# A change to a kernel

A Trainium2 kernel in raw Bass. Each change is traced through the code before it is run; then its result is given, and at the end why.

## The inputs

From the reference program:

~~~python
kernel_name = 'mk_rec_standalone_d1_rec_r8_705aee'
_drawn_inputs = setup_inputs
def setup_inputs(seed: int=0):
    np.random.seed(seed)
    _w = jnp.asarray
    def _rec_inputs():
        import jax
        import jax.numpy as jnp
        _rk = jax.random.key(seed)
        r_input = jax.random.randint(jax.random.fold_in(_rk, 1), (512, 200), 23, 149997, jnp.int32)
        return r_input
    r_input = _rec_inputs()
    def _L0_rec_setup():
        import jax, jax.numpy as jnp
        import numpy as np
        NTOKEN = 18750
        NINP = 64
        NHID = 2 * NINP
        NEDGE = 300000
        B, L = (64, 200)
        def gcn_conv(x, W, b, src, dst, n):
            h = x @ W
            deg = jnp.zeros((n,), h.dtype).at[dst].add(1.0) + 1.0
            dinv = jax.lax.rsqrt(deg)
            norm = dinv[src] * dinv[dst]
            agg = jax.ops.segment_sum(h[src] * norm[:, None], dst, num_segments=n)
            return agg + h * (dinv * dinv)[:, None] + b
        key = jax.random.key(seed)
        ks = jax.random.split(key, 8)
        def xavier(k, shape):
            scale = (2.0 / (shape[0] + shape[1])) ** 0.5
            return scale * jax.random.normal(k, shape, jnp.float32)
        emb = xavier(ks[0], (NTOKEN, NINP)).at[0].set(0.0)
        W1 = xavier(ks[1], (NINP, NHID))
        b1 = jnp.zeros((NHID,), jnp.float32)
        W2 = xavier(ks[2], (NHID, NINP))
        b2 = jnp.zeros((NINP,), jnp.float32)
        edge_index = jax.random.randint(ks[3], (2, NEDGE), 0, NTOKEN, dtype=jnp.int32).astype(jnp.int64)
        inp = jax.random.randint(ks[4], (B, L), 0, NTOKEN, dtype=jnp.int32).astype(jnp.int64)
        input_timestamp = jax.random.randint(ks[5], (B, L), 0, 37500, dtype=jnp.int32).astype(jnp.int64)
        return {'emb': emb, 'W1': W1, 'b1': b1, 'W2': W2, 'b2': b2, 'input': inp, 'input_timestamp': input_timestamp, 'edge_index': edge_index}
    _L0_rec_all = _L0_rec_setup()
    _L0_rec_in = {k: v for k, v in _L0_rec_all.items() if k in ('emb', 'W1', 'b1', 'W2', 'b2', 'input_timestamp', 'edge_index')}
    del _L0_rec_all
    return {'r_input': r_input, 'L0_rec_emb': _L0_rec_in['emb'], 'L0_rec_W1': _L0_rec_in['W1'], 'L0_rec_b1': _L0_rec_in['b1'], 'L0_rec_W2': _L0_rec_in['W2'], 'L0_rec_b2': _L0_rec_in['b2'], 'L0_rec_input_timestamp': _L0_rec_in['input_timestamp'], 'L0_rec_edge_index': _L0_rec_in['edge_index']}
def setup_inputs(seed=0):
    import zlib
    import numpy as np
    out = dict(_drawn_inputs(seed))
    spreads = {'L0_rec_b1': (0.0, 0.1), 'L0_rec_b2': (0.0, 0.1)}
    factors = {'L0_rec_emb': 8.0, 'L0_rec_W1': 8.0}
    for name, (base, spread) in spreads.items():
        noise = np.random.default_rng([zlib.crc32(name.encode()), seed]).standard_normal(out[name].shape)
        drawn = base * np.exp(spread * noise) if base else spread * noise
        out[name] = jnp.asarray(drawn.astype(out[name].dtype))
    for name, factor in factors.items():
        out[name] = (out[name] * factor).astype(out[name].dtype)
    return out
~~~

## The kernel

This version passes the check below. Parts that the changes do not touch are left out, as marked.

~~~python
from contextlib import ExitStack
import concourse.bass as bass
from concourse import mybir
ALU = mybir.AluOpType
ACT = mybir.ActivationFunctionType
AX = mybir.AxisListType
F32 = mybir.dt.float32
BF16 = mybir.dt.bfloat16
I32 = mybir.dt.int32
I16 = mybir.dt.int16
P = 128
NODES, F, HID, EDGES = 18750, 64, 128, 300000
# ... lines 13 to 15 left out
LAST = NODES - 1
# ... lines 17 to 19 left out
RCOLS = -(-RT // ROUND) * ROUND
FILL = 25
BLOCKS = -(-NODES // P)
BB = 8
NBATCH = 19
PADB = BB * NBATCH
FULLB = NODES // P
TAIL = NODES - FULLB * P
PARTS = 3
ROW = PARTS * F
ARENA = 260 * ROW
CHUNKS, SB = 5, 16
COLS = (1 << SB) // P
ALL = CHUNKS * COLS
# ... lines 34 to 41 left out
HH = 8
TT = 4
HALVES = EC // HH
HU = 6
SUP, SPE, ST = 4, 24, 68
ZB0 = SPE * SUP
ZB = BLOCKS - ZB0
ZT, ZLAST = 18, 10
# ... lines 50 to 53 left out
TQ = -(-PT // P)
BT = 4
FBS = BLOCKS - SUP + 1
FBMAX = (FBS * FBS - 1) * ((1 << 15) + 1)
SBT = ST // BT
NB = SPE * SBT
NPAIR = NB // 2
# ... lines 61 to 63 left out
def gcn_program(nc, r_input, emb, w1, b1, w2, b2, edges, out):
# ... lines 65 to 71 stand in the diff
        def sb(name, shape, dt):
            return ctx.enter_context(nc.sbuf_tensor(name, shape, dt))
        def sem(name):
            return ctx.enter_context(nc.semaphore(name))
        arena = sb("arena", [P, ARENA], BF16)
        xtab = arena[:, 0:PADB * ROW]
        xtab4 = xtab.rearrange("p (b a f) -> p b a f", a=PARTS, f=F)
        acc = arena[:, PADB * ROW:PADB * ROW + 2 * PADB * F].bitcast(F32)
        acc3 = acc.rearrange("p (b f) -> p b f", f=F)
# ... lines 81 to 90 left out
        rel = temp[:, ALL + 2 * TQ * P:ALL + 2 * TQ * P + TQ * P // 2].bitcast(I16)
# ... lines 92 to 107 left out
        grow = steps_oh[:, :, 0:BT * ROW]
        dwin = oh[:, :, :].rearrange("p h e -> p (h e)")[:, 0:2 * BT * SUP * P].rearrange("p (s t e) -> p s t e", s=2, t=BT)
# ... lines 110 to 115 stand in the diff
        sidx = sb("sidx", [P, DT], I32)
        free = res[:, :, :].rearrange("p n f -> p (n f)")
# ... lines 118 to 127 left out
        ends_i = sb("ends_i", [P, TQ], I32)
        ends_h = sb("ends_h", [P, TQ], BF16)
        ends_f = sb("ends_f", [P, TQ], F32)
# ... lines 131 to 138 stand in the diff
        diff = sb("diff", [P, P], F32)
        stepsum = sb("stepsum", [P, PADB], F32)
        colf = sb("colf", [P, P], F32)
        rowf = sb("rowf", [P, 1], F32)
        ident = sb("ident", [P, P], F32)
# ... lines 144 to 149 stand in the diff
        w1t = sb("w1t", [HID, P], F32)
# ... lines 151 to 153 left out
        b2r = sb("b2r", [P, F], F32)
        w12 = sb("w12", [P, P], F32)
        c12 = sb("c12", [P, F], F32)
# ... lines 157 to 170 left out
        lrow = sb("lrow", [P, F], F32)
        fill = zring[:, :, :].rearrange("p u f -> p (u f)")[:, 0:2 * FILL * F].bitcast(F32)
# ... lines 173 to 179 left out
        psum = [ctx.enter_context(nc.psum_tensor(f"ps{i}", [P, 512], F32)) for i in range(8)]
        pg = psum[0:2]
        py = [psum[2:4], psum[4:6]]
        pz = psum[6:8]
        emb_in = sem("emb_in")
# ... lines 185 to 197 left out
        root = sem("root")
# ... lines 199 to 205 stand in the diff
        turned = sem("turned")
        ev_dve = sem("ev_dve")
        ev_act = sem("ev_act")
        key_out = sem("key_out")
        sources_ready = sem("sources_ready")
        rel_ready = sem("rel_ready")
        rel_out = sem("rel_out")
        ends_ready = sem("ends_ready")
        bc = sem("bc")
        sorted_ready = sem("sorted_ready")
        srow_in = [sem(f"srow_in{s}") for s in range(2)]
        s_ready = sem("s_ready")
        gmm = sem("gmm")
        evac = sem("evac")
        d_ready = sem("d_ready")
        ymm = sem("ymm")
        y_evac = sem("y_evac")
        gathered = [sem(f"gathered{u}") for u in range(ZT)]
        zmm = sem("zmm")
        z_evac = sem("z_evac")
# ... lines 226 to 233 left out
        x_mm = sem("x_mm")
# ... lines 235 to 252 stand in the diff
        out_idx = sem("out_idx")
# ... lines 254 to 256 left out
        block = ctx.enter_context(nc.Block())
# ... lines 258 to 264 stand in the diff
        for k in range(1, SB + 1):
# ... lines 266 to 300 left out
        final, spare = cur, other
        SORT_STEPS = done
# ... lines 303 to 306 left out
        EV = [(sum(t[2] for t, d in zip(turns[:n], BY_DVE) if d), sum(t[2] for t, d in zip(turns[:n], BY_DVE) if not d))
              for n in range(len(turns) + 1)]
# ... lines 309 to 314 stand in the diff
            return x.rearrange("p (b f) -> p b f", f=F)
# ... lines 316 to 324 left out
        def _(sp):
            for n, side in ((1, dst_raw), (0, src_raw)):
                sp.dma_start(side[:, 0:EFULL], edges[n][0:EFULL * P].rearrange("(p j) -> p j", p=P)).then_inc(edge_in, 16)
            sp.dma_start(w1s[:, :], w1).then_inc(w_in, 16)
            sp.dma_start(w2s[:, :], w2).then_inc(w_in, 16)
            sp.dma_start(b1s[:, :], b1.rearrange("(h a) -> h a", a=1)).then_inc(w_in, 16)
            sp.dma_start(b2r[:, :], b2.rearrange("(a f) -> a f", a=1).to_broadcast([P, F])).then_inc(w_in, 16)
            sp.dma_start(req[:, :], r_input.rearrange("a b -> (a b)").rearrange("(p t) -> p t", p=P)).then_inc(req_in, 16)
            sp.wait_ge(const, 1)
            for n, side in ((1, dst_raw), (0, src_raw)):
                sp.dma_start(side[0:EREST, EFULL:EFULL + 1],
# ... lines 336 to 368 stand in the diff
            sp.wait_ge(filled, 16)
        @block.gpsimd
        def _(pool):
# ... lines 372 to 377 left out
            for k in range(SB):
# ... lines 379 to 384 left out
                pool.iota(dst, pattern=[d for d in pattern if d[1] > 1], base=0, channel_multiplier=0,
# ... lines 386 to 411 stand in the diff
                    many = pool.value_load(flag[0:1, 0:1], min_val=0, max_val=1)
                with pool.If(many >= 1):
                    pool.wait_ge(x_begin, layer + 1)
                    pool.dma_start(k_a, saved).then_inc(x_keys, 16)
                    with pool.Fori(0, ALL) as t:
# ... lines 417 to 431 stand in the diff
                for q in range(QG):
# ... lines 433 to 438 left out
                for q in range(QG):
                    with pool.If(most > r * ROUND + q * OG):
                        pool.wait_ge(got[q], (r + 1) * (16 * OG))
                        pool.sem_inc(held, 1)
# ... lines 443 to 447 left out
                for q in range(QG):
                    with pool.If(most > r * ROUND + q * OG):
                        pool.wait_ge(put[q], (r + 1) * (16 * OG))
                        pool.sem_inc(held, 1)
                pool.sem_inc(round_done, 1)
        @block.scalar
        def _(act):
            act.wait_ge(nlo_ready, 1)
            act.activation(first_sign[:, :], nlo[:, 0:1], ACT.Sign)
            with act.Fori(0, HALVES // HU) as i:
                for s in range(HU // 3):
# ... lines 459 to 461 left out
                                                   bias=nlo[:, bass.ds(i * (HU * HH) + ((3 * s + 2) * HH + t), 1)])
# ... lines 463 to 482 stand in the diff
                    if what != "from_l":
                        for c in range(turns[n_turn][2]):
                            to = dst[:, c * COLS:(c + 1) * COLS]
                            if k == SB + 1 and c == 4:
                                to = k_e[:, :]
                            if k == SB + 3 and c:
                                to = turns[n_turn][1][:, c * COLS:(c + 1) * COLS]
# ... lines 490 to 514 stand in the diff
                act.wait_ge(picked, 1)
# ... lines 516 to 518 left out
        def _(pe):
            visits = Count(pe, "pe_visits")
            pe.sem_inc(hist_mm, HFREE)
            pe.sem_inc(ymm, FREE)
            pe.sem_inc(zmm, ZT)
            pe.wait_ge(const, 2)
            pe.wait_ge(w_in, 64)
            pe.transpose(psum[6][:, 0:F], w1s[:, :], ident[0:F, 0:F]).then_inc(setup_mm, 1)
# ... lines 527 to 529 left out
            def count_half(bank, h, n, steps=None):
                blk = oh[:, h, P * HH:(P + BLOCKS) * HH].rearrange("p (s j t) -> p s j t", s=HH // TT, t=TT)
# ... lines 532 to 537 left out
                mm.then_inc(hist_mm, 1)
            def count_end(bank):
                pe.matmul(bank[:, 0:BLOCKS], ones[:, :], zero[:, :], start=False, stop=True).then_inc(counted, 1)
# ... lines 541 to 555 left out
            pe.wait_ge(deg_steps, 1)
# ... lines 557 to 562 stand in the diff
                    pe.wait_ge(ev_dve, EV[n][0])
                if EV[n][1]:
                    pe.wait_ge(ev_act, EV[n][1])
                for c in range(units):
                    for q in range(COLS // P):
                        mm = pe.transpose(psum[c][:, q * P:(q + 1) * P],
                                          src[:, c * COLS + q * P:c * COLS + (q + 1) * P], ident[:, :])
                    mm.then_inc(turned, 1)
# ... lines 571 to 576 stand in the diff
                for q in range(4 * c, min(4 * c + 4, TQ)):
                    mm = pe.transpose(psum[c][:, (q - 4 * c) * P:(q - 4 * c + 1) * P], final[:, q * P:(q + 1) * P], ident[:, :])
                mm.then_inc(turned, 1)
            pe.wait_ge(ends_ready, 1)
            for c in range(4):
                for q in range(4 * c, min(4 * c + 4, TQ)):
                    mm = pe.matmul(psum[4 + c][:, (q - 4 * c) * P:(q - 4 * c + 1) * P], ends_h[:, q:q + 1].to_broadcast([P, P]),
                                   ident_h[:, :], start=True, stop=True)
                mm.then_inc(bc, 1)
            pe.wait_ge(ends_ready, 2)
            pe.matmul(psum[0][:, 0:1], ones[:, :], bad_h[:, :], start=True, stop=True).then_inc(bc, 1)
            pe.wait_ge(sorted_ready, 1)
# ... lines 589 to 595 stand in the diff
                        fbp[0:1, j:j + 2], engines=[pe.engine], min_val=0, max_val=FBMAX,
                        skip_runtime_bounds_check_because="every field holds a clamped block number")[1]
                def gather(j, t, k):
# ... lines 599 to 602 left out
                    mm = pe.matmul(pg[t // 2][:, t % 2 * ROW:(t % 2 + 1) * ROW], s_oh[:, j // 2 % 2, k, e:e + P],
                                   arena[:, bass.ds(fb * ROW + k * ROW, ROW)], start=(k == 0), stop=(k == SUP - 1))
                    if t % 2 and k == SUP - 1:
                        mm.then_inc(gmm, 1)
# ... lines 607 to 610 left out
                def z_tiles(j):
                    for n in z_range(j):
                        blk, u = n // ZT, n % ZT
# ... lines 614 to 631 left out
                for j in range(NB):
# ... lines 633 to 638 left out
                    for t in range(BT):
                        if t % 2 == 0:
                            pe.wait_ge(evac, 2 * layer * NB + 2 * j + t // 2 + 1 + FREE)
# ... lines 642 to 645 left out
                with pe.If(many >= 1):
                    with pe.Fori(0, ALL) as t:
                        pe.wait_ge(x_idx, t + (layer * ALL + 1))
                        pe.transpose(psum[7][0:1, 0:P], xdsf[:, 0:1], ident[:, :]).then_inc(x_tr, 1)
                        pe.wait_ge(x_ends, t + (layer * ALL + 1))
                        pe.sem_inc(held, 1)
                        s = pe.value_load(xspan[0:1, 0:1], min_val=0, max_val=PADB - 1)
                        pe.wait_ge(x_got[layer], t * 16 + 16)
                        pe.sem_inc(held, 1)
                        with pe.Fori(0, s + 1) as j:
                            visits.add()
                            pe.wait_ge(x_oh, visits.value())
                            for a in range(PARTS):
                                mm = pe.matmul(psum[6][:, 0:F], xoh, zring[:, 0, a * F:(a + 1) * F],
                                               start=(a == 0), stop=(a == PARTS - 1))
# ... lines 661 to 687 stand in the diff
            chain = Count(dve, "dve_chain")
            blk_reg = dve.alloc_register("dve_block")
            at = [0]
# ... lines 691 to 693 left out
            def link(ins):
                at[0] += 1
                ins.then_inc(step, 1)
                dve.wait_ge(step, at[0])
            def one_hots(lane_of, block_of, half, h, n):
                dve.wait_ge(hist_mm, n)
                both = ((oh[:, h, 0:P * HH], lane_of, P), (oh[:, h, P * HH:(P + BLOCKS) * HH], block_of, BLOCKS))
                for o, d, m in both[0 if lane_of is not None else 1:]:
                    dve.tensor_tensor(o.rearrange("p (s j t) -> p s j t", s=HH // TT, t=TT),
                                      iorep[:, 0:m, :].unsqueeze(1).to_broadcast([P, HH // TT, m, TT]),
                                      d[:, bass.ds(half * HH, HH)].rearrange("p (s t) -> p s t", t=TT).unsqueeze(2)
                                      .to_broadcast([P, HH // TT, m, TT]), ALU.is_equal).then_inc(hist_oh, 1)
            dve.sem_inc(s_ready, FREE)
# ... lines 707 to 813 left out
            link(dve.tensor_tensor(nwt[:, :], dinv[:, :], dinv[:, :], ALU.mult))
            link(dve.tensor_tensor(nwt[:, :], nwt[:, :], deg[:, :], ALU.mult))
            link(dve.tensor_scalar(nwt[:, :], nwt[:, :], -0.5, 1.5, ALU.mult, ALU.add))
# ... lines 817 to 824 stand in the diff
                if n == 0:
# ... lines 826 to 834 left out
                elif n == 2:
# ... lines 836 to 839 left out
                    dve.sem_inc(counts_in, 1)
# ... lines 841 to 928 left out
            dve.wait_ge(step, at[0])
# ... lines 930 to 935 left out
            dve.sem_inc(sorted_ready, 1)
            more = dve.value_load(nmore_i[0:1, 0:1], min_val=1, max_val=MORE)
            with dve.Fori(0, more) as r:
# ... lines 939 to 944 left out
                chain.add()
# ... lines 946 to 967 stand in the diff
                    for k in range(SUP):
                        made = dve.tensor_scalar(s_oh[:, p % 2, k, :], srow[:, p % 2, :], lanes[:, k:k + 1], None, ALU.is_equal)
                    made.then_inc(s_ready, 1)
                def y_out(sl):
# ... lines 972 to 975 left out
                    done.then_inc(y_evac, 1)
                def z_out(blk):
                    dve.tensor_reduce(acc[:, (ZB0 + blk) * F:(ZB0 + blk + 1) * F],
                                      pz[blk % 2][:, 0:ROW].rearrange("p (a f) -> p f a", f=F), AX.X, ALU.add).then_inc(z_evac, 1)
                def taken_out(j0, j1):
                    for sl in range(SPE):
                        if j0 <= (sl + 1) * SBT - 1 < j1:
                            y_out(sl)
# ... lines 984 to 989 stand in the diff
                    taken_out(j - 2, j - 1)
                    for n in z_range(j):
                        dve.tensor_scalar(zoh[:, n % ZT, :], io_h[:, 0:P], dl[:, PT + n:PT + n + 1], None, ALU.is_equal)
                    for t in range(BT):
# ... lines 994 to 999 stand in the diff
                        cb = comp[:, 0:RCOLS].bitcast(I32)
                        rtmp = keys[:, 0:2 * RCOLS]
                        t0, t1 = rtmp[:, 0:RCOLS], rtmp[:, RCOLS:2 * RCOLS]
# ... lines 1003 to 1005 left out
                        link(dve.tensor_scalar(t0, comp[:, 0:RCOLS], 0.0, float(1 << 20), ALU.is_equal, ALU.mult))
                        link(dve.tensor_tensor(ccol[:, 1, :], t0, t1, ALU.add))
# ... lines 1008 to 1015 stand in the diff
                        ins.then_inc(x_chain, 1)
                        dve.wait_ge(x_chain, chain.value())
                    made_x = [layer * 12 * CHUNKS]
                    def prepared(ins):
# ... lines 1020 to 1032 stand in the diff
                        prepared(dve.tensor_scalar(t3, t0, float(SUP * P), float(-SUP * P), ALU.mult, ALU.add))
                        prepared(dve.tensor_tensor(t0.bitcast(F32), t2, t3, ALU.add))
# ... lines 1035 to 1041 left out
                    dve.sem_inc(held, 1)
                    with dve.Fori(0, ALL) as t:
                        then(dve.tensor_copy(xsrc[:, :], k_a[:, bass.ds(t, 1)].bitcast(I32)))
                        then(dve.tensor_copy(xdsf[:, :], k_b[:, bass.ds(t, 1)]))
                        dve.sem_inc(x_idx, 1)
                        dve.wait_ge(x_tr, t + (layer * ALL + 1))
                        dve.sem_inc(held, 1)
# ... lines 1049 to 1053 left out
                        dve.sem_inc(x_ends, 1)
                        dve.sem_inc(held, 1)
                        first = dve.value_load(xends_i[0:1, 0:1], min_val=0, max_val=PADB - 1)
                        s = dve.value_load(xspan[0:1, 0:1], min_val=0, max_val=PADB - 1)
                        with dve.Fori(0, s + 1) as j:
# ... lines 1059 to 1063 left out
                            dve.wait_ge(x_mm, visits.value())
# ... lines 1065 to 1088 stand in the diff
    import concourse.bacc as bacc
# ... lines 1090 to 1100 left out
~~~

## The check

Each version is built for the chip and then run in the instruction-level simulator with its race detector on. The run must end, and the outputs must be finite and agree with the reference within bounds. A version can fail by a data race, a semaphore race, a deadlock, NaN or inf, wrong values, a read of memory that it has not written, or a refusal by the build. The simulator fills memory that was never written with NaN and refuses most reads of bytes that still belong to an earlier tile.

## Change 1, to the kernel above

~~~diff
--- before.py
+++ after.py
@@ -65,7 +65,7 @@
     table = nc.dram_tensor("table", (PADB * P, ROW), BF16, kind="Internal").ap()
     srel = nc.dram_tensor("srel", (1, TQ * P * P), I16, kind="Internal").ap()
     saved = nc.dram_tensor("saved", (P, ALL), F32, kind="Internal").ap()
-    last = nc.dram_tensor("last", (1, F), F32, kind="Internal").ap()
+    table1 = nc.dram_tensor("table1", (PADB * P, ROW), BF16, kind="Internal").ap()
     nodes = nc.dram_tensor("nodes", (NODES, F), F32, kind="Internal").ap()
     ctx = ExitStack()
     with ctx:
@@ -110,6 +110,7 @@
         zring = sb("zring", [P, ZT, ROW], BF16)
         zoh = sb("zoh", [P, ZT, P], BF16)
         res = sb("res", [P, 2, BB * F], F32)
+        zt = res
         io_h = sb("io_h", [P, SUP * P], I16)
         lanes = sb("lanes", [P, SUP], F32)
         dl = sb("dl", [P, ALL], F32)
@@ -131,8 +132,7 @@
         fbp = sb("fbp", [1, TQ * P // BT], I32)
         fbq = sb("fbq", [1, TQ * P // BT], I32)
         half = sgn_l[:, :, :].rearrange("p n j -> p (n j)").bitcast(F32)
-        stage, zt = (half[:, n * 2 * BB * F:(n + 1) * 2 * BB * F].rearrange("p (n f) -> p n f", n=2) for n in range(2))
-        tnode = arena[:, PADB * ROW + 2 * PADB * F:PADB * ROW + 2 * PADB * F + 2 * BB * F].bitcast(F32)
+        xpart = half[:, 0:SUP * ROW].bitcast(BF16).rearrange("p (n k a f) -> p n k a f", n=2, k=SUP, a=PARTS)
         dinv = sb("dinv", [P, PADB], F32)
         deg = sb("deg", [P, PADB], F32)
         nwt = sb("nwt", [P, PADB], F32)
@@ -144,6 +144,7 @@
         ident_h = sb("ident_h", [P, P], BF16)
         ones = sb("ones", [P, P], BF16)
         onesf = sb("onesf", [P, P], F32)
+        minus_h = onesf[:, 0:P // 2].bitcast(BF16)
         zero = sb("zero", [P, BLOCKS], BF16)
         first_sign = sb("first_sign", [P, 1], F32)
         w1s = sb("w1s", [F, HID], F32)
@@ -199,7 +200,6 @@
         scaled = sem("scaled")
         hi_done = sem("hi_done")
         mid_done = sem("mid_done")
-        res_done = sem("res_done")
         lo_done = sem("lo_done")
         tab_out = sem("tab_out")
         k_stage = sem("k_stage")
@@ -235,18 +235,27 @@
         x_chain = sem("x_chain")
         held = sem("held")
         setup_mm = sem("setup_mm")
-        node_st = sem("node_st")
         node_tr = sem("node_tr")
         node_zt = sem("node_zt")
         node_mm = sem("node_mm")
         node_x = sem("node_x")
-        rows_ready = sem("rows_ready")
+        rest_mm = sem("rest_mm")
+        unit_sum = sem("unit_sum")
+        unit_x = sem("unit_x")
+        unit_hi = sem("unit_hi")
+        unit_res = sem("unit_res")
+        unit_mid = sem("unit_mid")
+        unit_lo = sem("unit_lo")
+        tab1_out = sem("tab1_out")
+        tab_in = sem("tab_in")
+        x_sums = sem("x_sums")
+        x_out = sem("x_out")
+        redone = sem("redone")
         nodes_out = sem("nodes_out")
         counts = sem("counts")
         picked = sem("picked")
         counts_in = sem("counts_in")
         count_tr = sem("count_tr")
-        last_out = sem("last_out")
         last_in = sem("last_in")
         fill_ready = sem("fill_ready")
         filled = sem("filled")
@@ -258,7 +267,8 @@
         OH_STEP = 2 * HU - HU // 3
         HFREE = 8
         FREE = 2
-        PIECES = [(0, 37), (37, 74), (74, 110), (110, FULLB)]
+        PIECES = [(0, 37), (37, 74), (74, 110), (110, BLOCKS)]
+        AFTER = [-1] * 6 + [1, 3, 5, 7, 8, 9, 10, 11, 12, 13, 14, 15, 16]
         steps = [("sign", 0, k_b, k_a, 0, ALL)]
         turns = []
         done, cur, other = 1, k_a, k_b
@@ -309,6 +319,15 @@
         def z_range(j):
             return range(DT * j // NB, DT * (j + 1) // NB)
         Z_LAST = [[j for j in range(NB) if min(blk * ZT + ZT, DT) - 1 in z_range(j)][0] for blk in range(ZB)]
+        UNITS = [(sl * SUP, SUP, (sl + 1) * SBT + 1) for sl in range(SPE)]
+        UNITS += [(ZB0 + n, min(2, ZB - n), Z_LAST[min(n + 1, ZB - 1)] + 2) for n in range(0, ZB, 2)]
+        UNITS = sorted(UNITS, key=lambda unit: unit[2])
+        NU = len(UNITS)
+        UNITS = [(b, n, min(at, NB)) for b, n, at in UNITS]
+        NODES_OUT = sum((b < FULLB) + (b + n > FULLB) for b, n, _ in UNITS)
+        LAG = 9
+        def units_at(j):
+            return [(u, b, n) for u, (b, n, at) in enumerate(UNITS) if at == j]
         def z_used(layer, u):
             return layer * (DT // ZT + (1 if u < DT % ZT else 0))
         def b3(x):
@@ -336,33 +355,54 @@
                              edges[n][EFULL * P:EDGES].rearrange("(p a) -> p a", a=1)).then_inc(edge_in, 16)
             sp.dma_start(acc3[:, 0:FULLB, :], emb[0:FULLB * P, :].rearrange("(b p) f -> p b f", p=P)).then_inc(emb_in, 16)
             sp.dma_start(acc3[0:TAIL, FULLB, :], emb[FULLB * P:NODES, :]).then_inc(emb_in, 16)
+            for g in range(NBATCH):
+                sp.wait_ge(lo_done, g + 1)
+                sp.dma_start(table[g * BB * P:(g + 1) * BB * P, :].rearrange("(b p) f -> p b f", p=P),
+                             xtab[:, g * BB * ROW:(g + 1) * BB * ROW].rearrange("p (b f) -> p b f", f=ROW)).then_inc(tab_out, 16)
+            sp.wait_ge(k_stage, SORT_STEPS)
+            sp.dma_start(saved, final).then_inc(key_out, 16)
+            sp.wait_ge(rel_ready, 1)
+            sp.dma_start(srel.rearrange("a (q r e) -> r (a q) e", r=P, e=P),
+                         rel.rearrange("p (q e) -> p q e", e=P)).then_inc(rel_out, 16)
+            sp.wait_ge(key_out, 16)
+            sp.wait_ge(rel_out, 16)
+            sp.wait_ge(sorted_ready, 1)
+            def unit_out(layer, u, b, n):
+                if layer == 0:
+                    sp.wait_ge(unit_lo, u + 1)
+                    sp.dma_start(table1[b * P:(b + n) * P, :].rearrange("(b p) f -> p b f", p=P),
+                                 xpart[:, u % 2, 0:n, :, :].rearrange("p b a f -> p b (a f)")).then_inc(tab1_out, 16)
+                else:
+                    sp.wait_ge(unit_x, NU + u + 1)
+                    whole = min(n, FULLB - b)
+                    if whole:
+                        sp.dma_start(nodes[b * P:(b + whole) * P, :].rearrange("(b p) f -> p b f", p=P),
+                                     acc3[:, b:b + whole, :]).then_inc(nodes_out, 16)
+                    if whole < n:
+                        sp.dma_start(nodes[FULLB * P:NODES, :], acc3[0:TAIL, FULLB, :]).then_inc(nodes_out, 16)
             for layer in range(2):
-                for g in range(NBATCH):
-                    sp.wait_ge(lo_done, layer * NBATCH + g + 1)
-                    sp.dma_start(table[g * BB * P:(g + 1) * BB * P, :].rearrange("(b p) f -> p b f", p=P),
-                                 xtab[:, g * BB * ROW:(g + 1) * BB * ROW].rearrange("p (b f) -> p b f", f=ROW)).then_inc(tab_out, 16)
-                if layer == 0:
-                    sp.wait_ge(k_stage, SORT_STEPS)
-                    sp.dma_start(saved, final).then_inc(key_out, 16)
-                    sp.wait_ge(rel_ready, 1)
-                    sp.dma_start(srel.rearrange("a (q r e) -> r (a q) e", r=P, e=P),
-                                 rel.rearrange("p (q e) -> p q e", e=P)).then_inc(rel_out, 16)
-                    sp.wait_ge(key_out, 16)
-                    sp.wait_ge(rel_out, 16)
-                    sp.wait_ge(sorted_ready, 1)
+                lag = LAG if layer == 0 else 4
                 for p in range(NPAIR):
+                    for j in (2 * p - 7, 2 * p - 6):
+                        for unit in units_at(j - lag):
+                            unit_out(layer, *unit)
                     sp.wait_ge(s_ready, layer * NPAIR + p + FREE - 1)
                     sp.dma_start(srow[:, p % 2, :],
                                  srel[0:1, p * 2 * BT * P:(p + 1) * 2 * BT * P].to_broadcast([P, 2 * BT * P])
                                  ).then_inc(srow_in[p % 2], 16)
-            sp.wait_ge(rows_ready, 1)
-            sp.dma_start(last, acc3[(LAST % P):(LAST % P) + 1, LAST // P, :]).then_inc(last_out, 16)
-            sp.wait_ge(last_out, 16)
-            sp.dma_start(lrow[:, :], last.to_broadcast([P, F])).then_inc(last_in, 16)
-            for n, (blk0, blk1) in enumerate(PIECES):
-                sp.wait_ge(rows_ready, n + 2)
-                sp.dma_start(nodes[blk0 * P:blk1 * P, :].rearrange("(b p) f -> p b f", p=P), acc3[:, blk0:blk1, :]).then_inc(nodes_out, 16)
-            sp.dma_start(nodes[FULLB * P:NODES, :], acc3[0:TAIL, FULLB, :]).then_inc(nodes_out, 16)
+                for j in range(2 * NPAIR - 7, NB + lag + 1):
+                    for unit in units_at(j - lag):
+                        unit_out(layer, *unit)
+                if layer == 0:
+                    sp.wait_ge(tab1_out, 16 * NU)
+                    sp.wait_ge(ymm, NB + FREE)
+                    sp.wait_ge(redone, 1)
+                    for lo, up in PIECES:
+                        sp.dma_start(xtab[:, lo * ROW:up * ROW].rearrange("p (b f) -> p b f", f=ROW),
+                                     table1[lo * P:up * P, :].rearrange("(b p) f -> p b f", p=P)).then_inc(tab_in, 16)
+            sp.wait_ge(nodes_out, 16 * NODES_OUT)
+            sp.wait_ge(redone, 2)
+            sp.dma_start(lrow[:, :], nodes[LAST:LAST + 1, :].to_broadcast([P, F])).then_inc(last_in, 16)
             rows = out.rearrange("a b f -> (a b) f").rearrange("(p r t) f -> p r (t f)", p=P, t=FILL)
             sp.wait_ge(fill_ready, 1)
             sp.dma_start(rows, fill.unsqueeze(1).to_broadcast([P, RT // FILL, FILL * F])).then_inc(filled, 16)
@@ -386,26 +426,17 @@
                           allow_small_or_imprecise_dtypes=True).then_inc(iotas, 1)
             many = None
             for layer in range(2):
-                for g in range(NBATCH):
-                    b = layer * NBATCH + g
-                    x, xt = acc3[:, g * BB:(g + 1) * BB, :], xtab4[:, g * BB:(g + 1) * BB, :, :]
-                    pool.wait_ge(hi_done, b + 1)
-                    if b >= 2:
-                        pool.wait_ge(mid_done, b - 1)
-                        pool.wait_ge(lo_done, b - 1)
-                    pool.tensor_tensor(b3(res[:, b % 2, :]), x, xt[:, :, 0, :], ALU.subtract).then_inc(res_done, 1)
-                    if layer == 0:
-                        pool.wait_ge(res_done, b + 1)
-                        pool.wait_ge(mid_done, b + 1)
-                        pool.tensor_tensor(xt[:, :, 2, :], b3(res[:, b % 2, :]), xt[:, :, 1, :], ALU.subtract).then_inc(lo_done, 1)
-                pool.wait_ge(tab_out, 16 * NBATCH * (layer + 1))
+                rows_of = (table, table1)[layer]
                 if layer == 0:
+                    pool.wait_ge(tab_out, 16 * NBATCH)
                     pool.wait_ge(sources_ready, 1)
+                else:
+                    pool.wait_ge(tab1_out, 16 * NU)
                 for n in range(DT):
                     u = n % ZT
                     pool.wait_ge(zmm, layer * DT + n + 1)
                     pool.indirect_dma_start(
-                        out=zring[:, u, :], out_offset=None, in_=table,
+                        out=zring[:, u, :], out_offset=None, in_=rows_of,
                         in_offset=bass.IndirectOffsetOnAxis(ap=sidx[:, n:n + 1], axis=0)).then_inc(gathered[u], 16)
                 if layer == 0:
                     pool.wait_ge(sorted_ready, 1)
@@ -417,15 +448,30 @@
                         pool.wait_ge(x_idx, t + (layer * ALL + 1))
                         pool.sem_inc(held, 1)
                         pool.indirect_dma_start(
-                            out=zring[:, 0, :], out_offset=None, in_=table,
+                            out=zring[:, 0, :], out_offset=None, in_=rows_of,
                             in_offset=bass.IndirectOffsetOnAxis(ap=xsrc[:, 0:1], axis=0)).then_inc(x_got[layer], 16)
+                    pool.wait_ge(x_sums, layer + 1)
+                    if layer == 0:
+                        pool.wait_ge(tab1_out, 16 * NU)
+                        for lo, up in PIECES:
+                            pool.dma_start(table1[lo * P:up * P, :].rearrange("(b p) f -> p b f", p=P),
+                                           xtab[:, lo * ROW:up * ROW].rearrange("p (b f) -> p b f", f=ROW)).then_inc(x_out, 16)
+                        pool.wait_ge(x_out, 64)
+                    else:
+                        pool.wait_ge(nodes_out, 16 * NODES_OUT)
+                        for lo, up in PIECES:
+                            up = min(up, FULLB)
+                            pool.dma_start(nodes[lo * P:up * P, :].rearrange("(b p) f -> p b f", p=P), acc3[:, lo:up, :]).then_inc(x_out, 16)
+                        pool.dma_start(nodes[FULLB * P:NODES, :], acc3[0:TAIL, FULLB, :]).then_inc(x_out, 16)
+                        pool.wait_ge(x_out, 144)
                     pool.nop()
+                pool.sem_inc(redone, 1)
             result = out.rearrange("a b f -> (a b) f")
             pool.wait_ge(counts, 1)
             most = pool.value_load(nreq[0:1, 0:1], min_val=0, max_val=RT)
             rounds = pool.value_load(nreq[0:1, 1:2], min_val=1, max_val=RCOLS // ROUND)
             pool.sem_inc(round_done, 1)
-            pool.wait_ge(nodes_out, 16 * (len(PIECES) + 1))
+            pool.wait_ge(nodes_out, 16 * NODES_OUT)
             with pool.Fori(0, rounds) as r:
                 pool.wait_ge(out_idx, r + 1)
                 pool.sem_inc(held, 1)
@@ -463,20 +509,27 @@
                     last_step.then_inc(hist_steps, 1)
             act.wait_ge(deg_ready, 1)
             act.activation(nwt[:, :], deg[:, :], ACT.Sqrt).then_inc(root, 1)
-            def high(b):
-                g = b % NBATCH
-                if b < NBATCH:
-                    act.wait_ge(scaled, 1)
-                else:
-                    act.wait_ge(node_x, g + 1)
-                act.activation(xtab4[:, g * BB:(g + 1) * BB, 0, :], acc3[:, g * BB:(g + 1) * BB, :], ACT.Copy).then_inc(hi_done, 1)
-            def middle(b):
-                g = b % NBATCH
-                act.wait_ge(res_done, b + 1)
-                act.activation(xtab4[:, g * BB:(g + 1) * BB, 1, :], b3(res[:, b % 2, :]), ACT.Copy).then_inc(mid_done, 1)
-            for g in range(NBATCH):
-                high(g)
-                middle(g)
+            def weigh(g):
+                blocks = range(g * BB, (g + 1) * BB)
+                parts = xtab4[:, g * BB:(g + 1) * BB, :, :]
+                act.wait_ge(node_tr, g + 1)
+                act.activation(zt[:, g % 2, :], psum[5][:, :], ACT.Copy).then_inc(node_zt, 1)
+                act.wait_ge(node_mm, g + 1)
+                for q, blk in enumerate(blocks):
+                    made = act.activation(acc3[:, blk, :], psum[6][:, q * F:(q + 1) * F], ACT.Copy, scale=dinv[:, blk:blk + 1])
+                made.then_inc(node_x, 1)
+                act.wait_ge(node_x, g + 1)
+                act.activation(parts[:, :, 0, :], acc3[:, g * BB:(g + 1) * BB, :], ACT.Copy).then_inc(hi_done, 1)
+                act.wait_ge(rest_mm, 2 * g + 1)
+                act.activation(parts[:, :, 1, :], b3(psum[5][:, :]), ACT.Copy).then_inc(mid_done, 1)
+                act.wait_ge(rest_mm, 2 * g + 2)
+                act.activation(parts[:, :, 2, :], b3(psum[6][:, :]), ACT.Copy).then_inc(lo_done, 1)
+            def weigh_after(n):
+                for g in range(NBATCH):
+                    if AFTER[g] == n:
+                        weigh(g)
+            act.wait_ge(scaled, 1)
+            weigh_after(-1)
             n_turn = 0
             for what, k, src, dst, before, wide in steps:
                 if what in ("from_l", "from_t", "units"):
@@ -490,25 +543,25 @@
                             act.wait_ge(turned, TURNED[n_turn] + c + 1)
                             sign = float(SIGNS[k][c]) if what == "units" else 1.0
                             act.activation(to, psum[c][:, 0:COLS], ACT.Copy, scale=sign).then_inc(ev_act, 1)
+                    weigh_after(n_turn)
                     n_turn += 1
             for layer in range(2):
-                for j in range(NB):
-                    act.wait_ge(ymm, layer * NB + j - 1 + FREE)
-                    for h in range(2):
-                        act.wait_ge(gmm, 2 * layer * NB + 2 * j + h + 1)
-                        act.activation(grow[:, j % 2, h * 2 * ROW:(h + 1) * 2 * ROW], pg[h][:, 0:2 * ROW],
-                                       ACT.Copy).then_inc(evac, 1)
-                if layer == 0:
-                    for g in range(NBATCH + 2):
-                        if g < NBATCH:
-                            act.wait_ge(node_tr, g + 1)
-                            if g >= 2:
-                                act.wait_ge(node_mm, g - 1)
-                            act.activation(zt[:, g % 2, :], psum[g % 2][:, :], ACT.Copy).then_inc(node_zt, 1)
-                        if 1 <= g < NBATCH + 1:
-                            high(NBATCH + g - 1)
-                        if g >= 2:
-                            middle(NBATCH + g - 2)
+                for j in range(NB + LAG):
+                    if j < NB:
+                        act.wait_ge(ymm, layer * NB + j - 1 + FREE)
+                        for h in range(2):
+                            act.wait_ge(gmm, 2 * layer * NB + 2 * j + h + 1)
+                            act.activation(grow[:, j % 2, h * 2 * ROW:(h + 1) * 2 * ROW], pg[h][:, 0:2 * ROW],
+                                           ACT.Copy).then_inc(evac, 1)
+                    if layer == 0:
+                        for u, b, n in units_at(j - 3):
+                            act.wait_ge(unit_x, u + 1)
+                            if u >= 2:
+                                act.wait_ge(tab1_out, 16 * (u - 1))
+                            act.activation(xpart[:, u % 2, 0:n, 0, :], acc3[:, b:b + n, :], ACT.Copy).then_inc(unit_hi, 1)
+                        for u, b, n in units_at(j - 5):
+                            act.wait_ge(unit_res, u + 1)
+                            act.activation(xpart[:, u % 2, 0:n, 1, :], b3(res[:, u % 2, 0:n * F]), ACT.Copy).then_inc(unit_mid, 1)
             act.wait_ge(counts, 1)
             rounds = act.value_load(nreq[0:1, 1:2], min_val=1, max_val=RCOLS // ROUND)
             with act.Fori(0, rounds) as r:
@@ -557,6 +610,32 @@
             pe.matmul(psum[4][:, 0:BLOCKS], diff[:, :], stepsum[:, 0:BLOCKS], start=True, stop=True).then_inc(setup_mm, 1)
             pe.wait_ge(deg_ready, 1)
             pe.matmul(psum[6][:, 0:BLOCKS], onesf[:, :], deg[:, 0:BLOCKS], start=True, stop=True).then_inc(setup_mm, 1)
+            def weigh(g):
+                x = acc[:, g * BB * F:(g + 1) * BB * F]
+                parts = xtab4[:, g * BB:(g + 1) * BB, :, :]
+                if g:
+                    pe.wait_ge(lo_done, g)
+                for q in range(BB // 2):
+                    mm = pe.transpose(psum[5][:, q * P:(q + 1) * P], x[:, q * P:(q + 1) * P], ident[:, :])
+                mm.then_inc(node_tr, 1)
+                pe.wait_ge(node_zt, g + 1)
+                for q in range(BB // 2):
+                    mm = pe.matmul(psum[6][:, q * P:(q + 1) * P], zt[:, g % 2, q * P:(q + 1) * P], w12[:, :], start=True, stop=True)
+                mm.then_inc(node_mm, 1)
+                pe.wait_ge(hi_done, g + 1)
+                pe.matmul(psum[5][:, :], ident[:, :], x, start=True, stop=False)
+                pe.matmul(b3(psum[5][:, :]), minus_h, parts[:, :, 0, :], start=False, stop=True).then_inc(rest_mm, 1)
+                pe.wait_ge(mid_done, g + 1)
+                pe.matmul(psum[6][:, :], ident[:, :], x, start=True, stop=False)
+                pe.matmul(b3(psum[6][:, :]), minus_h, parts[:, :, 0, :], start=False, stop=False)
+                pe.matmul(b3(psum[6][:, :]), minus_h, parts[:, :, 1, :], start=False, stop=True).then_inc(rest_mm, 1)
+            def weigh_after(n):
+                for g in range(NBATCH):
+                    if AFTER[g] == n:
+                        weigh(g)
+            pe.wait_ge(emb_in, 32)
+            pe.wait_ge(scaled, 1)
+            weigh_after(-1)
             for n, (ready, src, units) in enumerate(turns):
                 pe.wait_ge(k_stage, ready)
                 if EV[n][0]:
@@ -571,6 +650,7 @@
                 if n == RND0 + 1:
                     pe.wait_ge(counts_in, 1)
                     pe.transpose(psum[7][0:1, 2 * P:3 * P], cnt[:, 0:1], ident[:, :]).then_inc(count_tr, 1)
+                weigh_after(n)
             pe.wait_ge(k_stage, SORT_STEPS)
             pe.wait_ge(ev_act, EV[-1][1])
             for c in range(4):
@@ -589,7 +669,7 @@
             many = pe.value_load(flag[0:1, 0:1], min_val=0, max_val=1)
             for layer in range(2):
                 if layer:
-                    pe.wait_ge(lo_done, 2 * NBATCH)
+                    pe.wait_ge(tab_in, 16 * len(PIECES))
                 packed = [None, None]
                 def windows(j):
                     packed[0:2] = nc.values_load_multi_w_load_instructions(
@@ -661,27 +741,6 @@
                             mm.then_inc(x_mm, 1)
                         pe.nop()
                     pe.nop()
-                if layer == 0:
-                    def rows_t(g):
-                        pe.wait_ge(node_st, g + 1)
-                        if g >= 2:
-                            pe.wait_ge(node_zt, g - 1)
-                        for q in range(BB // 2):
-                            mm = pe.transpose(psum[g % 2][:, q * P:(q + 1) * P], stage[:, g % 2, q * P:(q + 1) * P], ident[:, :])
-                        mm.then_inc(node_tr, 1)
-                    def rows_mm(g):
-                        pe.wait_ge(node_zt, g + 1)
-                        if g >= 2:
-                            pe.wait_ge(node_x, g - 1)
-                        for q in range(BB // 2):
-                            mm = pe.matmul(psum[2 + g % 2][:, q * P:(q + 1) * P], zt[:, g % 2, q * P:(q + 1) * P], w12[:, :],
-                                           start=True, stop=True)
-                        mm.then_inc(node_mm, 1)
-                    rows_t(0)
-                    for g in range(NBATCH):
-                        if g + 1 < NBATCH:
-                            rows_t(g + 1)
-                        rows_mm(g)
         @block.vector
         def _(dve):
             visits = Count(dve, "dve_visits")
@@ -817,8 +876,7 @@
             link(dve.tensor_tensor(dinv[:, :], dinv[:, :], nwt[:, :], ALU.mult))
             note(dve.memset(dinv[:, BLOCKS:PADB], 0.0))
             link(dve.tensor_scalar(dinv[:, FULLB:BLOCKS], rowf[:, :], float(TAIL), dinv[:, FULLB:BLOCKS], ALU.is_lt, ALU.mult))
-            dve.wait_ge(emb_in, 32)
-            link(dve.tensor_tensor(acc3, acc3, dinv[:, :].unsqueeze(2).to_broadcast([P, PADB, F]), ALU.mult))
+            link(dve.tensor_scalar(minus_h, ident[:, :], -1.0, None, ALU.mult))
             dve.sem_inc(scaled, 1)
             def requests(n):
                 t0, t1 = (ccol[:, q, 0:RT] for q in range(2))
@@ -946,22 +1004,6 @@
                 dve.tensor_copy(comp[:, bass.ds(r * 8 + DONE8, 8)], top8[:, :]).then_inc(x_chain, 1)
                 dve.wait_ge(x_chain, chain.value())
             many = dve.value_load(flag[0:1, 0:1], min_val=0, max_val=1)
-            def node_stage(g):
-                d3 = dinv[:, g * BB:(g + 1) * BB].unsqueeze(2).to_broadcast([P, BB, F])
-                if g >= 2:
-                    dve.wait_ge(node_tr, g - 1)
-                dve.tensor_tensor(b3(stage[:, g % 2, :]), acc3[:, g * BB:(g + 1) * BB, :], d3, ALU.mult).then_inc(node_st, 1)
-            def node_next(g):
-                d3 = dinv[:, g * BB:(g + 1) * BB].unsqueeze(2).to_broadcast([P, BB, F])
-                dve.wait_ge(node_mm, g + 1)
-                if g:
-                    dve.wait_ge(node_x, g)
-                link(dve.tensor_tensor(b3(tnode[:, :]), b3(psum[2 + g % 2][:, :]), c12[:, :].unsqueeze(1).to_broadcast([P, BB, F]), ALU.add))
-                dve.tensor_tensor(acc3[:, g * BB:(g + 1) * BB, :], b3(tnode[:, :]), d3, ALU.mult).then_inc(node_x, 1)
-            def node_low(g):
-                xt = xtab4[:, g * BB:(g + 1) * BB, :, :]
-                dve.wait_ge(mid_done, NBATCH + g + 1)
-                dve.tensor_tensor(xt[:, :, 2, :], b3(res[:, (NBATCH + g) % 2, :]), xt[:, :, 1, :], ALU.subtract).then_inc(lo_done, 1)
             for layer in range(2):
                 def s_build(p):
                     dve.wait_ge(srow_in[p % 2], 16 * (layer * NPAIR // 2 + p // 2 + 1))
@@ -984,6 +1026,36 @@
                     for blk in range(ZB):
                         if j0 <= Z_LAST[blk] < j1:
                             z_out(blk)
+                def units_step(j):
+                    for u, b, n in units_at(j - 1):
+                        sums = sum(sl * SUP <= b for sl in range(SPE)) if b < ZB0 else 0
+                        if sums:
+                            dve.wait_ge(y_evac, layer * SPE + sums + FREE)
+                        else:
+                            dve.wait_ge(z_evac, layer * ZB + b + n - ZB0 + FREE)
+                        add = c12 if layer == 0 else b2r
+                        for blk in range(b, b + n):
+                            made = dve.scalar_tensor_tensor(out=acc3[:, blk, :], in0=acc3[:, blk, :], scalar=dinv[:, blk:blk + 1],
+                                                            in1=add[:, :], op0=ALU.mult, op1=ALU.add)
+                        made.then_inc(unit_x if layer else unit_sum, 1)
+                    if layer:
+                        return
+                    for u, b, n in units_at(j - 2):
+                        dve.wait_ge(unit_sum, u + 1)
+                        dve.tensor_tensor(acc3[:, b:b + n, :], acc3[:, b:b + n, :],
+                                          dinv[:, b:b + n].unsqueeze(2).to_broadcast([P, n, F]), ALU.mult).then_inc(unit_x, 1)
+                    for u, b, n in units_at(j - 4):
+                        dve.wait_ge(unit_hi, u + 1)
+                        if u >= 2:
+                            dve.wait_ge(unit_mid, u - 1)
+                            dve.wait_ge(unit_lo, u - 1)
+                        dve.tensor_tensor(b3(res[:, u % 2, 0:n * F]), acc3[:, b:b + n, :], xpart[:, u % 2, 0:n, 0, :],
+                                          ALU.subtract).then_inc(unit_res, 1)
+                    for u, b, n in units_at(j - 6):
+                        dve.wait_ge(unit_mid, u + 1)
+                        dve.wait_ge(unit_res, u + 1)
+                        dve.tensor_tensor(xpart[:, u % 2, 0:n, 2, :], b3(res[:, u % 2, 0:n * F]), xpart[:, u % 2, 0:n, 1, :],
+                                          ALU.subtract).then_inc(unit_lo, 1)
                 s_build(0)
                 for j in range(NB):
                     dve.wait_ge(ymm, layer * NB + j - 1 + FREE)
@@ -994,6 +1066,7 @@
                         made = dve.tensor_scalar(dwin[:, j % 2, t, :], io_h[:, :], dl[:, j * BT + t:j * BT + t + 1],
                                                  None, ALU.is_equal)
                     made.then_inc(d_ready, 1)
+                    units_step(j)
                     if j % 2 == 0 and j // 2 + 1 < NPAIR:
                         s_build(j // 2 + 1)
                     if layer and j == NB - 1:
@@ -1008,8 +1081,8 @@
                         dve.sem_inc(picked, 1)
                 dve.wait_ge(ymm, (layer + 1) * NB + FREE)
                 taken_out(NB - 2, NB)
-                dve.wait_ge(y_evac, (layer + 1) * SPE + FREE)
-                dve.wait_ge(z_evac, (layer + 1) * ZB + FREE)
+                for j in range(NB, NB + LAG):
+                    units_step(j)
                 with dve.If(many >= 1):
                     def then(ins):
                         chain.add()
@@ -1020,13 +1093,19 @@
                         made_x[0] += 1
                         ins.then_inc(x_prep, 1)
                         dve.wait_ge(x_prep, made_x[0])
+                    if layer == 0:
+                        dve.wait_ge(tab1_out, 16 * NU)
+                    else:
+                        dve.wait_ge(nodes_out, 16 * NODES_OUT)
+                    then(dve.tensor_tensor(acc3, xtab4[:, :, 0, :], xtab4[:, :, 1, :], ALU.add))
+                    then(dve.tensor_tensor(acc3, acc3, xtab4[:, :, 2, :], ALU.add))
                     dve.sem_inc(x_begin, 1)
                     dve.wait_ge(x_keys, 16 * (layer + 1))
                     dve.sem_inc(held, 1)
                     for c in range(CHUNKS):
                         key = k_a[:, c * COLS:(c + 1) * COLS].bitcast(I32)
                         to = k_b[:, c * COLS:(c + 1) * COLS]
-                        t0, t1, t2, t3 = (x[:, q, :].bitcast(I32) for x in (stage, zt) for q in range(2))
+                        t0, t1, t2, t3 = (half[:, q * COLS:(q + 1) * COLS].bitcast(I32) for q in range(4))
                         prepared(dve.tensor_scalar(t0, key, 24, None, ALU.logical_shift_right))
                         prepared(dve.tensor_scalar(t1.bitcast(F32), t0, float(HIGH), None, ALU.is_lt))
                         prepared(dve.tensor_scalar(t2, key, SUP * P - 1, None, ALU.bitwise_and))
@@ -1065,24 +1144,20 @@
                             rows_of = acc[:, bass.ds(at_blk * F, F)]
                             then(dve.tensor_tensor(rows_of, psum[6][:, 0:F], rows_of, ALU.add))
                         dve.nop()
+                    by_root = dinv[:, :].unsqueeze(2).to_broadcast([P, PADB, F])
+                    then(dve.tensor_tensor(acc3, acc3, by_root, ALU.mult))
+                    then(dve.tensor_tensor(acc3, acc3, (b2r if layer else c12)[:, :].unsqueeze(1).to_broadcast([P, PADB, F]), ALU.add))
+                    if layer == 0:
+                        then(dve.tensor_tensor(acc3, acc3, by_root, ALU.mult))
+                        for a in range(PARTS):
+                            then(dve.tensor_copy(xtab4[:, :, a, :], acc3))
+                            if a < PARTS - 1:
+                                then(dve.tensor_tensor(acc3, acc3, xtab4[:, :, a, :], ALU.subtract))
+                    dve.sem_inc(x_sums, 1)
                     dve.nop()
-                if layer == 0:
-                    for g in range(NBATCH + 3):
-                        if g < NBATCH:
-                            node_stage(g)
-                        if 1 <= g < NBATCH + 1:
-                            node_next(g - 1)
-                        if g >= 3:
-                            node_low(g - 3)
-            for n, (blk0, blk1) in enumerate([(FULLB, BLOCKS)] + PIECES):
-                m = blk1 - blk0
-                if n == 1:
-                    dve.wait_ge(last_in, 16)
-                    link(dve.tensor_copy(fill.rearrange("p (t f) -> p t f", f=F), lrow[:, :].unsqueeze(1).to_broadcast([P, FILL, F])))
-                    dve.sem_inc(fill_ready, 1)
-                link(dve.tensor_tensor(acc3[:, blk0:blk1, :], acc3[:, blk0:blk1, :], dinv[:, blk0:blk1].unsqueeze(2).to_broadcast([P, m, F]), ALU.mult))
-                link(dve.tensor_tensor(acc3[:, blk0:blk1, :], acc3[:, blk0:blk1, :], b2r[:, :].unsqueeze(1).to_broadcast([P, m, F]), ALU.add))
-                dve.sem_inc(rows_ready, 1)
+            dve.wait_ge(last_in, 16)
+            link(dve.tensor_copy(fill.rearrange("p (t f) -> p t f", f=F), lrow[:, :].unsqueeze(1).to_broadcast([P, FILL, F])))
+            dve.sem_inc(fill_ready, 1)
 _INS = ["r_input", "L0_rec_emb", "L0_rec_W1", "L0_rec_b1", "L0_rec_W2", "L0_rec_b2", "L0_rec_edge_index"]
 def kernel(**inputs):
     import numpy as np
~~~

### Trace

1. The hunks, in order.
- DRAM: `last` goes, `table1` comes.
- Buffers: `zt` aliases `res`. `stage` and `tnode` go. `xpart` is 768 fp32 words of `half`, as bf16 [2,4,3,64]. `minus_h` is the first 64 fp32 columns of `onesf`.
- Semaphores: `rest_mm`, `unit_*`, `tab1_out`, `tab_in`, `x_sums`, `x_out`, `redone` are added.
- Tables: `PIECES` ends at BLOCKS, `AFTER` and `UNITS` are new.
- SP: table writes happen once, `unit_out` is interleaved with `srow` loads, `xtab` is reloaded from `table1`, `lrow` comes from `nodes`.
- Pool: the residual arithmetic goes, layer 1 gathers from `table1`, and the overflow path rewrites `table1` or `nodes`.
- ACT and PE: `weigh(g)` runs between sort turns on psum[5] and psum[6]. ACT gets hi/mid for units.
- DVE: the up-front scaling goes, `units_step` comes, the overflow path rebuilds `acc`.

2. Mathematics. Formerly the first table was dinv*emb, with w12 applied after summing. Now it is dinv*(emb·w12), and `units_step` forms acc*dinv + c12, then times dinv. The row sum is linear, so the results match. Layer 1 forms acc*dinv + b2r, as the removed tail did.

3. `weigh(0)`: PE transposes x into psum[5] (`node_tr` 1), ACT copies to `zt[0]` (`node_zt` 1), PE writes psum[6] (`node_mm` 1), ACT writes `acc3` (`node_x` 1) and hi (`hi_done` 1). PE then overwrites psum[5] with x-hi, after `node_zt` and `hi_done`, so ACT has finished with both banks. ACT writes mid. PE overwrites psum[6] with x-hi-mid, and `lo_done` follows. At g=1, `pe.wait_ge(lo_done, g)` frees both banks. The groups are 512 fp32 columns, one bank, `start=True` first. The operands are fp32 pairs or bf16 pairs, both reading SBUF.

4. Could unwritten `acc` padding spread NaN through the transposes? The old code multiplied the whole of `acc3` by dinv, and NaN times 0 would already have stayed NaN, so those bytes are initialised. `pe.wait_ge(emb_in, 32)` and `scaled` precede the read. The printed lines do not show when w12 is written or when DVE last reads the old psum[6] total.

5. Turns use psum[0..4], so psum[5] and psum[6] are separate. PE and ACT both place `weigh_after(n)` behind turn n, in the same order, so neither waits for a later part of the other. The number of turns is left out; `AFTER` needs 17.

6. Layer 0 gathers read `xtab` lo, written by ACT. SP waits for `lo_done` 19 before any `srow` DMA; `srow_in` gates DVE, and `s_ready` gates PE. That chain orders the read.

7. Units: SPE=24 gives 24 units of four blocks; ZB=51 gives 26 units, so NU=50 and blocks 0..146 are covered. For sl=0, at=18: `taken_out(16,17)` at j=18 emits `y_out(0)`, and `units_step(19)` uses it. For sl=23, at is clamped from 409 to 408, y_out comes in `taken_out(406,408)`, and the unit runs at j=409. Its lo is at 414, inside `range(NB, NB + LAG)`, whose last value is 416.

8. Deadlock? DVE at at+4 waits for ACT's hi at at+3, which needs gathers whose `d_ready` was already issued. SP issues the unit at 2p-7 or 2p-6 = at+9, before pair p, while `s_build(p)` sits at DVE step 2p-2, at least at+13; lo was made at at+6. The cluster at the end (405, 408, 408) also clears: the third unit's hi needs the DMA for the unit at 405, whose lo comes at DVE step 411, before the 412 step that needs the new hi. No cycle is seen.

9. Reuse of `xpart[:, u % 2]`. ACT waits `act.wait_ge(tab1_out, 16 * (u - 1))`, meant to say that units 0..u-2 have been stored. Which DMAs can have raised `tab1_out` by then? SP waits only `unit_lo, u + 1` and then issues; it never waits for completion between two units. Unit u-1 has its own slot and needs no later act from ACT, so its DMA can already be out.

10. By numbers: z unit 0 has tile 35 as last. 910j/408 passes 35 at j=16 (910*16//408 = 35 excludes 35, 910*17//408 = 37), so the range holding 35 is j=16, and at=18. Sorting keeps them as units 0 and 1. SP issues both stores together in the `units_at(j - lag)` loop at j=27, each adding 16 to `tab1_out`. The next z unit reaches at about 34, so ACT's unit 2 waits for `tab1_out` >= 16 at about step 37.

11. Are the two stores ordered? Both are on SP's queue, but the Trainium skill's page "DMA: Bandwidth & Descriptors" states that completion is not FIFO per issuing engine, and that two DMAs in flight sharing one semaphore let the later one's engine completions fill the earlier one's count. So 16 can be met by DMA 1 alone or by a mixture, while DMA 0 still reads `xpart[:, 0]`. No other wait of ACT by then is on the semaphore that DMA 0's store itself raises: `unit_x` and `gmm` come from DVE and PE. The same holds for later u. Elsewhere the stream is split per slot (`srow_in[p % 2]`, `gathered[u]`) or awaited at its full total.

12. Other waits on shared counts: `tab1_out` 16*NU, `tab_in` 64, and `nodes_out` total are full totals. `x_out` 64 is awaited before layer 1 adds 80 to reach 144. These have no competing increment.

13. `xtab` reload: `ymm` NB+FREE, `tab1_out` total and `redone` 1 precede it. PE waits `tab_in` 64. Rows of `table1` above block 146 stay unwritten, and `xtab` padding blocks keep layer 0's zeros. Whether any `sidx` names a row above 18815 is decided in omitted lines.

14. `half` in the overflow path: 4*512 = 2048 fp32 words, the old extent, used after `tab1_out` 16*NU in layer 0.

15. Weighing: the arithmetic and the schedule hold as far as printed. The fault that follows from visible lines is the partial wait on `tab1_out`, met by either of two unordered DMA completions; the overwrite of `xpart` is its consequence. A semaphore race is the forecast, with the doubt that the two stores may be spaced far enough, or treated as ordered, for it to go unreported.

Verdict before the run: it fails with a semaphore race (chance of passing: 40 in 100).

### Result

The version failed with a semaphore race.

~~~text
SemaphoreRace: SP (I-612) increments semaphore 183:tab1_out from 752 to 768 and is not ordered after Activation (I-12565)'s wait for it >= 752, which can be met by SP (I-610) (incremented it to 752) and also by this update: on hardware the wait may pass after either.
~~~

## Trying a fix

Step 9 found it, with step 11. `act.wait_ge(tab1_out, 16 * (u - 1))` at u=48 asks for 752; I-610 is unit 46's store and I-612, to 768, unit 47's. Counting stores per `xpart` slot ends the mixing; the waits for the total must then cover both counters.

~~~diff
--- before.py
+++ after.py
@@ -247,5 +247,5 @@
         unit_mid = sem("unit_mid")
         unit_lo = sem("unit_lo")
-        tab1_out = sem("tab1_out")
+        tab1_out = [sem(f"tab1_out{s}") for s in range(2)]
         tab_in = sem("tab_in")
         x_sums = sem("x_sums")
@@ -372,5 +372,5 @@
                     sp.wait_ge(unit_lo, u + 1)
                     sp.dma_start(table1[b * P:(b + n) * P, :].rearrange("(b p) f -> p b f", p=P),
-                                 xpart[:, u % 2, 0:n, :, :].rearrange("p b a f -> p b (a f)")).then_inc(tab1_out, 16)
+                                 xpart[:, u % 2, 0:n, :, :].rearrange("p b a f -> p b (a f)")).then_inc(tab1_out[u % 2], 16)
                 else:
                     sp.wait_ge(unit_x, NU + u + 1)
@@ -395,5 +395,6 @@
                         unit_out(layer, *unit)
                 if layer == 0:
-                    sp.wait_ge(tab1_out, 16 * NU)
+                    for tab1_parity in range(2):
+                        sp.wait_ge(tab1_out[tab1_parity], 16 * len(range(tab1_parity, NU, 2)))
                     sp.wait_ge(ymm, NB + FREE)
                     sp.wait_ge(redone, 1)
@@ -432,5 +433,6 @@
                     pool.wait_ge(sources_ready, 1)
                 else:
-                    pool.wait_ge(tab1_out, 16 * NU)
+                    for tab1_parity in range(2):
+                        pool.wait_ge(tab1_out[tab1_parity], 16 * len(range(tab1_parity, NU, 2)))
                 for n in range(DT):
                     u = n % ZT
@@ -453,5 +455,6 @@
                     pool.wait_ge(x_sums, layer + 1)
                     if layer == 0:
-                        pool.wait_ge(tab1_out, 16 * NU)
+                        for tab1_parity in range(2):
+                            pool.wait_ge(tab1_out[tab1_parity], 16 * len(range(tab1_parity, NU, 2)))
                         for lo, up in PIECES:
                             pool.dma_start(table1[lo * P:up * P, :].rearrange("(b p) f -> p b f", p=P),
@@ -558,5 +561,5 @@
                             act.wait_ge(unit_x, u + 1)
                             if u >= 2:
-                                act.wait_ge(tab1_out, 16 * (u - 1))
+                                act.wait_ge(tab1_out[u % 2], 16 * (u // 2))
                             act.activation(xpart[:, u % 2, 0:n, 0, :], acc3[:, b:b + n, :], ACT.Copy).then_inc(unit_hi, 1)
                         for u, b, n in units_at(j - 5):
@@ -1095,5 +1098,6 @@
                         dve.wait_ge(x_prep, made_x[0])
                     if layer == 0:
-                        dve.wait_ge(tab1_out, 16 * NU)
+                        for tab1_parity in range(2):
+                            dve.wait_ge(tab1_out[tab1_parity], 16 * len(range(tab1_parity, NU, 2)))
                     else:
                         dve.wait_ge(nodes_out, 16 * NODES_OUT)
~~~

Unit u waits for `u // 2` stores of its own slot, the last being unit u-2. The next store on that counter needs unit u's `unit_lo`, hence ACT's wait first, so no increment competes. With NU=50 each slot ends at 400, and one semaphore more is used. No new cycle arises, since the wait names fewer stores. The remaining risk is a second fault behind this one, in the `xtab` reload or in unwritten rows of `table1`. Chance of passing: 77 in 100.

The patched version passed the check.

The run confirms that a counter per slot removes the reported race and that the full-total waits on both counters are met; the patched version was not run on a chip. The fault is cured, and the interleaved stores are kept. ACT now names 24 stores of one slot, where it named 47 of both, so no overlap is given up; one more semaphore is spent. No other partial wait on shared store counts is printed.

## Why change 1 failed

The rule that decides comes from the page that step 11 names, and the message applies it: completion is not FIFO per issuing engine. Before the change, the printed table stores were awaited at their full total, and no slot was rewritten on part of it. A chip could pass the failing wait while unit 46's store still read its slot, and so write wrong rows to `table1`; not run, and the gap from 392 to 405 makes it rare.

The trace in hindsight. The forecast was right and by the right cause. Steps 9 and 11 decided it.

Step 11 is false in "The same holds for later u". For u = 3 the `at` values are 34 and 35. ACT waits for 32 at step 38, while `unit_mid` of unit 2 comes at step 39, so unit 2's store is ordered after the wait. Step 9's "needs no later act from ACT" is false for the same u: unit 2 still needs its `unit_mid` from ACT after that wait. The count stays open at 405 and 408, where unit 47's store can be issued before ACT's wait for unit 48 and nothing has yet told ACT that unit 46's store is finished: unit 47's `unit_lo` comes at DVE step 411, and DVE waits for unit 48's hi only at 412. A gap of 3 alone does not open it: for the units at 66 and 69, SP's preceding wait on `s_ready` already orders the first one's store after ACT's wait for the second.

Step 11 is also false in that 16 can be met "by DMA 1 alone" while DMA 0 still reads. Both stores have 128 partitions outermost and so spread over the same 16 rings of one queue, and within a ring a later packet's write comes after an earlier packet's read. All 16 increments of DMA 1 would therefore mean that DMA 0 has read its slot. The mixture is what fails: some engines have counted both stores while another engine still reads for the earlier one, since nothing is ordered across engines.

The result settles the closing doubt whether the stores would be treated as ordered. Steps 4, 5 and 13 left points to omitted lines; the patched version passed with those lines as they were.

To carry over. When several DMAs share a semaphore and a buffer slot is reused on a partial count, check whether a later slot's store can be in flight at that wait. The wait is safe if each increment that it does not count is ordered after the wait, or after the increments that it counts. Where neither holds, counting per slot is one cure: each wait is then for every increment issued so far on its semaphore.
